# A change to a kernel

A Trainium2 kernel in raw Bass. Each change is traced through the code before it is run; then its result is given, and at the end why.

## The inputs

The reference program's inputs, by name, type and shape:

~~~text
L0_attn_x: float32 [2, 4096, 512]
L0_attn_time_maa_x: float32 [512]
L0_attn_time_maa: float32 [4, 1, 1, 512]
L0_attn_maa_w1: float32 [128, 512]
L0_attn_maa_w2: float32 [4, 32, 512]
L0_attn_decay_w1: float32 [64, 512]
L0_attn_decay_w2: float32 [64, 512]
L0_attn_aaa_w1: float32 [16, 512]
L0_attn_aaa_w2: float32 [16, 512]
L0_attn_kkk_w1: float32 [16, 512]
L0_attn_kkk_w2: float32 [16, 512]
L0_attn_gate_w1: float32 [128, 512]
L0_attn_gate_w2: float32 [128, 512]
L0_attn_ma_w1: float32 [16, 512]
L0_attn_ma_w2: float32 [16, 512]
L0_attn_mk_w1: float32 [16, 512]
L0_attn_mk_w2: float32 [16, 512]
L0_attn_time_decay: float32 [512]
L0_attn_time_faaaa: float32 [512]
L0_attn_time_aaaaa: float32 [512]
L0_attn_time_misc_a: float32 [512]
L0_attn_time_misc_k: float32 [512]
L0_attn_Wr: float32 [512, 512]
L0_attn_Wk: float32 [512, 512]
L0_attn_Wv: float32 [512, 512]
L0_attn_Wo: float32 [512, 512]
L0_attn_ln_w: float32 [512]
L0_attn_ln_b: float32 [512]
L0_ffn_weight_q: int8 [512, 512]
L0_ffn_weight_scale: float32 [512]
L0_ffn_bias: float32 [512]
~~~

## The kernel

This version passes the check below. Parts that the changes do not touch are left out, as marked.

~~~python
from contextlib import ExitStack
import concourse.bass as bass
from concourse import mybir
F32 = mybir.dt.float32
BF16 = mybir.dt.bfloat16
I32 = mybir.dt.int32
ALU = mybir.AluOpType
ACT = mybir.ActivationFunctionType
AX = mybir.AxisListType
P = 128
HS = 32
CHUNK = 32
HALF = CHUNK // 2
TB = 64
# ... lines 15 to 17 left out
KK_FLOOR = 1e-24
# ... lines 19 to 24 left out
def count(i, per_tile, k):
    return i * per_tile + k
def rwkv_ffn_kernel(nc, a, out):
    B, T, C = a["x"].shape
    KB = C // P
    QH = P // HS
    NC = TB // CHUNK
    G = KB * B * NC
    GS = KB * B
    TOK = B * TB
    W = KB * TOK
    NT = T // TB
    assert TOK == P and W == 512 and C % P == 0
    with ExitStack() as ctx:
# ... lines 39 to 42 left out
        w_r, w_k, w_v, w_o = (sb(f"w_{n}", [P, KB, C]) for n in "rkvo")
        w_ffn_int = sb("w_ffn_int", [P, KB, C, 2], I32)
        w_ffn = sb("w_ffn", [P, KB, C], BF16)
        w_maa1 = sb("w_maa1", [P, KB, P])
# ... lines 47 to 50 left out
        w2 = sb("w2", [P, 5, C])
        DEC, AAA, MA, KKK, MK = range(5)
# ... lines 53 to 59 left out
        head_ones = sb("head_ones", [P, P])
# ... lines 61 to 77 left out
        mix = sb("mix", [P, KB, B, TB])
        lo = sb("lo", [P, TOK])
        XWA, XK, XV, XRG = range(4)
        xm = [sb(f"xm_{n}", [P, KB, B, TB]) for n in ("wa", "k", "v", "rg")]
        hid = [sb(f"hid_{n}", [P, TOK]) for n in ("wa", "k", "g")]
        z = sb("z", [P, W])
        sig = sb("sig", [P, W])
        lnsig = sb("lnsig", [P, W])
        cum = sb("cum", [P, W])
        ga, gma, gmk = sb("ga", [P, W]), sb("gma", [P, W]), sb("gmk", [P, W])
        kraw, kk, sq, rn = (sb(n, [P, W]) for n in ("kraw", "kk", "sq", "rn"))
# ... lines 89 to 91 left out
        val = sb("val", [P, W])
        aq = sb("aq", [P, G, 2, CHUNK])
        bt, kt = sb("bt", [P, G, CHUNK]), sb("kt", [P, G, CHUNK])
        spare = w_ffn_int[:].rearrange("p k n two -> p (k n two)").bitcast(F32)
        spare_used = [0]
        def in_spare(groups):
            lo_, hi_ = spare_used[0], spare_used[0] + groups * HS
            assert hi_ <= KB * C * 2
            spare_used[0] = hi_
            return spare[:, lo_:hi_].rearrange("p (g t) -> p g t", t=HS)
# ... lines 102 to 107 stand in the diff
        mt = sb("mt", [P, G, CHUNK])
        et = in_spare(G)
        pt = in_spare(G)
        pw = sb("pw", [P, G, 2, CHUNK])
        rhs_sb = sb("rhs_sb", [P, GS, HS])
        u_sb = sb("u_sb", [P, GS, HS])
        state = [sb(f"state{n}", [P, GS, HS]) for n in range(2)]
# ... lines 115 to 118 left out
        rkv = sb("rkv", [P, W])
# ... lines 120 to 125 left out
        q_bf = sb("q_bf", [P, C], BF16)
        qT = sb("qT", [P, KB, TOK], BF16)
        x2b = sb("x2b", [P, C])
# ... lines 129 to 135 stand in the diff
        pe_turns = sem("pe_turns")
        (p_xT, p_lo, p_xm, p_hid, p_hg, p_z, p_a, p_ma, p_mk, p_k, p_kkk, p_ss, p_v, p_r) = (
            sem(f"p_{n}") for n in "xT lo xm hid hg z a ma mk k kkk ss v r".split())
        (v_st1, v_xn, v_xx, v_mix, v_xm, v_sigc, v_w, v_cum, v_kk, v_ss, v_kkn, v_a, v_b, v_k1,
# ... lines 140 to 142 left out
        (a_carry, a_xT, a_lo, a_hid, a_hg, a_z, a_sig, a_a, a_ma, a_mk, a_k, a_sq, a_lnsig, a_p, a_pinv,
         a_lnss, a_rn, a_ew, a_v, a_r) = (
            sem(f"a_{n}") for n in
            "carry xT lo hid hg z sig a ma mk k sq lnsig p pinv lnss rn ew v r".split())
# ... lines 147 to 156 stand in the diff
        (v_z1, v_z2, v_yg, v_x2, v_st2, v_x2n, v_qs, v_q1, v_q2, v_ffn) = (
            sem(f"v_{n}") for n in "z1 z2 yg x2 st2 x2n qs q1 q2 ffn".split())
        a_yc, a_ysq, a_lnv, a_rstd, a_qT = (sem(f"a_{n}") for n in "yc ysq lnv rstd qT".split())
        g_z3, g_rs2, g_x2b, g_out = (sem(f"g_{n}") for n in "z3 rs2 x2b out".split())
# ... lines 161 to 199 left out
        GH, SH = G // 2, GS // 2
# ... lines 201 to 209 left out
        def singles(bank, n=0):
# ... lines 211 to 258 left out
        def _(pool):
# ... lines 260 to 299 left out
            def add(out_, in0, in1):
# ... lines 301 to 304 left out
            def mixed_inputs(i, first, last):
                for n in range(first, last + 1):
                    pool.wait_ge(v_xm, count(i, 4, n + 1))
                    add(xm[n][:], xm[n][:], xT[:, :, :, 1:]).then_inc(g_xm, 1)
            def key_gate(i):
# ... lines 310 to 330 left out
            def enter(m):
                pool.wait_ge(v_pl, count(m, 1, 1))
                pl = plast[:].unsqueeze(2).to_broadcast([P, G, CHUNK])
# ... lines 334 to 336 left out
            def bonus(m):
                pool.wait_ge(v_q, count(m, 1, 1))
                mul(qk, aq[:, :, 1, :], kt[:]).then_inc(g_qk, 1)
            def decayed_state(m, c, h):
                pool.wait_ge(v_state, count(m, STEPS, step(c, h)))
                s = step_half(h)
                pl = plast[:].rearrange("p (g c) -> p g c", c=NC)[:, s, c:c + 1].to_broadcast([P, SH, HS])
# ... lines 344 to 397 left out
        def _(act):
            def run(out_, in_, func, **kw):
                return nc.scalar.activation(out_, in_, func, **kw)
            def front_transposed(i):
                act.wait_ge(g_xm, count(i, 4, 0))
                act.wait_ge(v_mix, count(i, 1, 0))
                run(xT[:, :, :, 0:1], xT[:, :, :, TB:TB + 1], ACT.Copy).then_inc(a_carry, 1)
                act.wait_ge(a_carry, count(i, 1, 1))
                act.wait_ge(p_xT, count(i, 1, 1))
                run(xT[:, :, :, 1:], fb[0][:].rearrange("p (k b t) -> p k b t", k=KB, b=B),
# ... lines 408 to 417 stand in the diff
                act.wait_ge(p_hg, count(i, 1, 1))
                run(hid[2][:], fb[1][:, 0:TOK], ACT.Tanh).then_inc(a_hg, 1)
# ... lines 420 to 443 stand in the diff
                act.wait_ge(v_ss, count(i, 1, 1))
                run(rn[:], rn[:], ACT.Ln, scale=SS_SCALE).then_inc(a_lnss, 1)
            def exponentials(i):
                act.wait_ge(a_lnss, count(i, 1, 1))
                run(rn[:], rn[:], ACT.Exp, scale=-0.5, bias=ss_shift[:]).then_inc(a_rn, 1)
                act.wait_ge(v_cum, count(i, 1, 1))
                run(pinv[:], cum[:], ACT.Exp, scale=-DECAY_SCALE).then_inc(a_pinv, 1)
                cum_c = cum[:].rearrange("p (g t) -> p g t", t=CHUNK)
                act.wait_ge(v_pl, count(i, 1, 0))
                run(pdec[:, :, 1:], cum_c, ACT.Exp, scale=DECAY_SCALE).then_inc(a_p, 1)
            def key_decay(i):
                act.wait_ge(v_wm, count(i, 1, 1))
                run(z[:], z[:], ACT.Exp).then_inc(a_ew, 1)
            def queries(i):
                act.wait_ge(p_r, count(i, 1, 1))
                act.wait_ge(v_q, count(i, 1, 0))
# ... lines 460 to 466 stand in the diff
                run(pw[:, half(h), 0, :], pairs(rb[h])[:, :, 0, :], ACT.Copy).then_inc(done, 1)
            def power1(m, h):
                act.wait_ge(p_p1, count(m, 2, h + 1))
                run(pw[:, half(h), 0, :], singles(rb[h]), ACT.Copy).then_inc(a_p1, 1)
            def cross(m, h):
                act.wait_ge(p_et, count(m, 2, h + 1))
                run(mt[:, half(h)], singles(rb[h], 1), ACT.Copy).then_inc(a_et, 1)
            def solution(m, c, h):
                act.wait_ge(p_u, count(m, STEPS, step(c, h)))
                run(u_sb[:, step_half(h)], solutions(step_bank(c, h)), ACT.Copy).then_inc(a_u, 1)
            def outputs(m, c, h):
                act.wait_ge(v_snew, count(m, STEPS, step(c, h)))
                act.wait_ge(p_yc, count(m, 1, 0))
                run(y_sb[:].rearrange("p (g c t) -> p g c t", c=NC, t=CHUNK)[:, step_half(h), c, :],
                    step_part(step_bank(c, h), OUT), ACT.Copy).then_inc(a_y, 1)
# ... lines 482 to 489 left out
            def log_variance(n):
                act.wait_ge(p_var, count(n, 1, 1))
                run(gn_rstd[:], ob[:], ACT.Ln, bias=gn_eps[:]).then_inc(a_lnv, 1)
            def inverse_deviation(n):
                act.wait_ge(a_lnv, count(n, 1, 1))
                run(gn_rstd[:], gn_rstd[:], ACT.Exp, scale=-0.5).then_inc(a_rstd, 1)
            def quantised(n):
                act.wait_ge(p_qT, count(n, 1, 1))
                run(qT[:], ob[:].bitcast(BF16)[:, 0:W].rearrange("p (k t) -> p k t", k=KB),
                    ACT.Copy).then_inc(a_qT, 1)
            def tile_step(i, mix=True, project=True, solve=True, finish=True):
# ... lines 501 to 546 stand in the diff
                        solution(m, 0, h)
                    output_gate(m)
                    for h in range(2):
                        outputs(m, 0, h)
# ... lines 551 to 568 stand in the diff
            tile_step(0, solve=False, finish=False)
            tile_step(1, finish=False)
# ... lines 571 to 576 left out
        def _(dve):
            V = nc.vector
            def tt(out_, in0, in1, op):
                return V.tensor_tensor(out_, in0, in1, op)
            def by_chunk(t):
                return t[:].rearrange("p (g t) -> p g t", t=CHUNK)
# ... lines 583 to 603 left out
            def mixed_inputs(i, first, last):
                for n in range(first, last + 1):
                    dve.wait_ge(p_xm, count(i, 4, n + 1))
                    g = (1, 2, 3, 0)[n]
                    bank = fb[MIX_BANK[n]]
                    for k in range(KB):
                        ins = V.scalar_tensor_tensor(
                            xm[n][:, k], bank[:, k * TOK:(k + 1) * TOK].rearrange("p (b t) -> p b t", b=B),
                            maa[:, g, k:k + 1], xx[:, k], ALU.add, ALU.mult)
                    ins.then_inc(v_xm, 1)
# ... lines 614 to 627 stand in the diff
                V.scalar_tensor_tensor(kmod[:], gma[:], -1.0, ga[:], ALU.add, ALU.mult).then_inc(v_k1, 1)
            def key_decay(i):
                dve.wait_ge(a_lnsig, count(i, 1, 1))
                tt(z[:], z[:], lnsig[:], ALU.min).then_inc(v_w, 1)
                dve.wait_ge(v_w, count(i, 1, 1))
                dve.wait_ge(a_mk, count(i, 1, 1))
                V.scalar_tensor_tensor(z[:], z[:], -0.5, gmk[:], ALU.add, ALU.mult).then_inc(v_wm, 1)
            def removal_directions(i):
                dve.wait_ge(a_rn, count(i, 1, 1))
                dve.wait_ge(v_kk, count(i, 1, 1))
                tt(kk[:], kk[:], rn[:], ALU.mult).then_inc(v_kkn, 1)
            def decayed(i):
# ... lines 640 to 644 left out
                V.scalar_tensor_tensor(bt[:], by_chunk(ga), -1.0, by_chunk(pinv), ALU.mult,
                                       ALU.mult).then_inc(v_b, 1)
                dve.wait_ge(a_r, count(i, 1, 1))
                tt(aq[:, :, 1, :], r_raw, pdec[:, :, 1:], ALU.mult).then_inc(v_q, 1)
                dve.wait_ge(g_k4, count(i, 1, 1))
                tt(kt[:], by_chunk(kmod), by_chunk(pinv), ALU.mult).then_inc(v_k, 1)
            def enter(m):
                dve.wait_ge(a_p, count(m, 1, 1))
                V.tensor_copy(plast[:].unsqueeze(2), pdec[:, :, CHUNK:]).then_inc(v_pl, 1)
# ... lines 654 to 659 stand in the diff
                dve.wait_ge(g_bl, count(m, 1, 1))
                V.transpose(pm[:, :, 2, :], bl).then_inc(v_blT, 1)
            def masked(out_, bank, mask):
                return tt(out_.rearrange("p g j t -> p g (j t)"),
# ... lines 664 to 666 left out
            def scores_b(m, h):
                dve.wait_ge(p_sb, count(m, 2, h + 1))
                V.transpose(mt[:, half(h)], pairs(rb[h])[:, :, 0, :]).then_inc(v_mt, 1)
                masked(pm[:, half(h), 0:2, :], rb[h], mask_b).then_inc(v_pm, 1)
            def scores_k(m, h):
                dve.wait_ge(p_sk, count(m, 2, h + 1))
                masked(km[:, half(h), 0:2, :], rb[2 + h], mask_k).then_inc(v_km, 1)
            def transpose_power(m, h, ready, done):
                dve.wait_ge(ready, count(m, 2, h + 1))
                V.transpose(pt[:, half(h)], pw[:, half(h), 0, :]).then_inc(done, 1)
            def add_power(m, h, done):
                tt(pw[:, half(h), 1, :], pairs(rb[h])[:, :, 1, :], pw[:, half(h), 1, :], ALU.add).then_inc(done, 1)
            def half_inverse(m, h):
                dve.wait_ge(p_t3, count(m, 2, h + 1))
                tt(pw[:, half(h), 1, :], singles(rb[h]), pw[:, half(h), 1, :], ALU.add).then_inc(v_t3, 1)
                dve.wait_ge(v_t3, count(m, 2, h + 1))
                V.transpose(pt[:, half(h)], pw[:, half(h), 1, :]).then_inc(v_t3T, 1)
# ... lines 684 to 686 left out
            def right_hand_sides(m, c, h):
                dve.wait_ge(p_rhs, count(m, STEPS, step(c, h)))
                V.transpose(rhs_sb[:, step_half(h)], step_part(step_bank(c, h), RHS)).then_inc(v_rhs, 1)
            def update_state(m, c, h):
                s = step_half(h)
                dve.wait_ge(p_s, count(m, STEPS, step(c, h)))
                V.transpose(s_new[:, s], step_part(step_bank(c, h), NEW)).then_inc(v_snew, 1)
                dve.wait_ge(v_snew, count(m, STEPS, step(c, h)))
                dve.wait_ge(g_sold, count(m, STEPS, step(c, h)))
                tt(state[(c + 1) % 2][:, s], s_new[:, s], s_old[:, s], ALU.add).then_inc(v_state, 1)
# ... lines 697 to 703 stand in the diff
                dve.wait_ge(v_z1, count(n, 1, 1))
                for k in range(KB):
                    c = slice(k * TOK, (k + 1) * TOK)
                    ins = V.tensor_scalar(yc[:, c], yc[:, c], ln_w[:, k:k + 1], ln_b[:, k:k + 1], ALU.mult,
                                          ALU.add)
                ins.then_inc(v_z2, 1)
            def gate_heads(n):
                dve.wait_ge(g_z3, count(n, 1, 1))
                dve.wait_ge(a_g, count(n, 1, 1))
                tt(yc[:], yc[:], gate[:], ALU.mult).then_inc(v_yg, 1)
            def residual(n):
# ... lines 715 to 724 left out
            def quantise(n):
# ... lines 726 to 737 left out
            def feed_forward(n):
                dve.wait_ge(p_ffn, count(n, 1, 1))
                V.scalar_tensor_tensor(o_sb[:], ob[:], qs[:, 1:2], ffn_scale[:], ALU.mult,
                                       ALU.mult).then_inc(v_ffn, 1)
            def tile_step(i, mix=True, project=True, solve=True, finish=True):
                j, m, n = i + 1, i - 1, i - 2
                if solve:
                    enter(m)
                    scores_b(m, 0)
                    token_major_values(m)
                    scores_b(m, 1)
                if mix:
                    norm_input(j)
                if solve:
                    for h in range(2):
                        scores_k(m, h)
                if mix:
                    normalised(j)
                if solve:
                    for h in range(2):
                        transpose_power(m, h, a_p1, v_p1T)
                if project:
                    removal_keys(i)
                if solve:
                    token_major_keys(m)
                    for h in range(2):
                        transpose_power(m, h, a_p2, v_p2T)
                        add_power(m, h, v_t1)
                if project:
                    decay_sums(i)
                if solve:
                    transpose_power(m, 0, a_p3, v_p3T)
                    add_power(m, 0, v_t2)
                if project:
                    key_gate(i)
                if solve:
                    transpose_power(m, 1, a_p3, v_p3T)
                    add_power(m, 1, v_t2)
                if project:
                    key_norm(i)
                if solve:
                    for h in range(2):
                        half_inverse(m, h)
                if mix:
                    shift_mix(j)
                if solve:
                    inverse(m, 0)
                if project:
                    key_decay(i)
                if finish:
                    head_norm(n)
                if solve:
                    inverse(m, 1)
                    for h in range(2):
                        right_hand_sides(m, 0, h)
                if finish:
                    gate_heads(n)
                if mix:
                    mixed_inputs(j, XWA, XWA)
                if solve:
                    bonus(m)
                if project:
                    removal_directions(i)
                if solve:
                    for h in range(2):
                        update_state(m, 0, h)
                if mix:
                    mixed_inputs(j, XK, XK)
                if solve:
                    for h in range(2):
                        right_hand_sides(m, 1, h)
                if finish:
                    residual(n)
                if project:
                    decayed(i)
                if finish:
                    quantise(n)
                if mix:
                    mixed_inputs(j, XV, XV)
                if solve:
                    for h in range(2):
                        update_state(m, 1, h)
                if mix:
                    mixed_inputs(j, XRG, XRG)
                if finish:
                    feed_forward(n)
            dve.wait_ge(loaded, ALL_LOADED)
            dve.wait_ge(const_done, 1)
            V.tensor_copy(w_ffn[:], w_ffn_int[:, :, :, 0])
            for k in range(KB):
                V.tensor_scalar(head_f[:, k, :], head_ones[:], faaaa[:, k:k + 1], None, ALU.mult)
            V.tensor_scalar(head_avg[:], head_ones[:], 1.0 / HS, None, ALU.mult).then_inc(dve_const, 1)
            dve.wait_ge(dve_const, 1)
            tt(head_center[:], ident[:], head_avg[:], ALU.subtract).then_inc(const_done, 1)
# ... lines 832 to 840 left out
        def _(pe):
            mm = nc.tensor.matmul
            def full(bank, weights, x, blocks, n=TOK):
# ... lines 844 to 848 left out
            def second(bank, weights, hidden):
                for o in range(KB):
                    ins = mm(bank[:, o * TOK:(o + 1) * TOK], weights[:, o * P:(o + 1) * P], hidden[:],
                             start=True, stop=True)
                return ins
            def systems(groups):
# ... lines 855 to 918 stand in the diff
            def gate_hidden(i):
                pe.wait_ge(v_rkv, count(i, 1, 0))
                full(fb[1], w_gate1, xm[XRG], [0]).then_inc(p_hg, 1)
# ... lines 922 to 927 stand in the diff
            def bonus(m):
                pe.wait_ge(g_qk, count(m, 1, 1))
# ... lines 930 to 932 left out
                             start=True, stop=True)
                ins.then_inc(p_rk, 1)
# ... lines 935 to 955 stand in the diff
                hold()
# ... lines 957 to 979 stand in the diff
                hold()
                product(h, 0, pt, lambda q, g: pw[q, g, 1, :]).then_inc(p_t3, 1)
            def cross(m, h):
                pe.wait_ge(g_et, count(m, 2, h + 1))
                pe.wait_ge(v_t3, count(m, 2, h + 1))
                hold()
                product(h, 1, et, lambda q, g: pw[q, g, 1, :]).then_inc(p_et, 1)
# ... lines 987 to 991 left out
            def from_values(m, c, h):
                bank = step_bank(c, h)
# ... lines 994 to 1002 left out
            def from_state(m, c, h):
                bank, old = step_bank(c, h), state[c % 2]
# ... lines 1005 to 1010 left out
            def solve_step(m, c, h):
                bank = step_bank(c, h)
# ... lines 1013 to 1019 left out
            def from_solutions(m, c, h):
                bank = step_bank(c, h)
# ... lines 1022 to 1037 left out
            def project_out(n, blocks):
# ... lines 1039 to 1044 left out
            def quantised(n):
# ... lines 1046 to 1050 left out
            def feed_forward(n):
                pe.wait_ge(a_qT, count(n, 1, 1))
                for k in range(KB):
                    ins = mm(ob[:], qT[:, k, :], w_ffn[:, k, :], start=(k == 0), stop=(k == KB - 1))
                ins.then_inc(p_ffn, 1)
# ... lines 1056 to 1197 stand in the diff
            tile_step(0, solve=False, finish=False)
            tile_step(1, finish=False)
# ... lines 1200 to 1236 left out
~~~

## The check

Each version is built for the chip and then run in the instruction-level simulator with its race detector on. The run must end, and the outputs must be finite and agree with the reference within bounds. A version can fail by a data race, a semaphore race, a deadlock, NaN or inf, wrong values, a read of memory that it has not written, or a refusal by the build. The simulator fills memory that was never written with NaN and refuses most reads of bytes that still belong to an earlier tile. The race detector takes semaphore waits and drains, with what follows from them, as order. Queue order serves between TensorE's matmuls and transposes, except in the row-tile case below; on another engine it does not order a compute instruction's write after an earlier compute instruction's read, whatever the distance. It also counts as data races, when nothing orders them, two engines on one PSUM bank and 32-partition quadrant, reads included; two matmuls from different row tiles of one tiling mode into one bank and quadrant; and two Pool instructions in which different Q7 cores both read or both write the same 16 partitions, the cores being counted from each operand's start partition. A wait on an engine's compute instruction covers its earlier compute instructions. Most reads of SBUF or PSUM bytes last written under another tensor's name are refused, padding included.

## Change 1, to the kernel above

~~~diff
--- before.py
+++ after.py
@@ -102,6 +102,7 @@
         plast = sb("plast", [P, G])
         vT = sb("vT", [P, G, HS])
         bl, kl = in_spare(G), in_spare(G)
+        val_kept = in_spare(G)
         qk = in_spare(G)
         pm = sb("pm", [P, G, 3, CHUNK])
         km = sb("km", [P, G, 3, CHUNK])
@@ -129,7 +130,7 @@
         o_sb = sb("o_sb", [P, C])
         banks = [ctx.enter_context(nc.psum_tensor(f"bank{n}", [P, 512], F32)) for n in range(8)]
         fb, ob, rb = banks[:3], banks[3], banks[4:]
-        MIX_BANK = (0, 2, 0, 1)
+        MIX_BANK = (2, 0, 2, 2)
         (loaded, x_loaded, res_loaded, stored, zeroed, pool_const, dve_const, const_done) = (
             sem(n) for n in ("loaded", "x_loaded", "res_loaded", "stored", "zeroed", "pool_const",
                              "dve_const", "const_done"))
@@ -147,10 +148,10 @@
         g_rs1, g_xm, g_k2, g_k3, g_k4, g_b0 = (sem(f"g_{n}") for n in "rs1 xm k2 k3 k4 b0".split())
         (p_sb, p_sk, p_p1, p_p2, p_p3, p_t3, p_et, p_t, p_rhs, p_u, p_s, p_g, p_rk) = (
             sem(f"p_{n}") for n in "sb sk p1 p2 p3 t3 et t rhs u s g rk".split())
-        (v_pl, v_vT, v_blT, v_klT, v_pm, v_mt, v_km, v_p1T, v_t1, v_p2T, v_t2, v_p3T, v_t3, v_t3T, v_t,
+        (v_pl, v_vT, v_kept, v_blT, v_klT, v_pm, v_mt, v_km, v_p1T, v_t1, v_p2T, v_t2, v_p3T, v_t3, v_t3T, v_t,
          v_rhs, v_snew, v_state, v_rkv) = (
             sem(f"v_{n}") for n in
-            "pl vT blT klT pm mt km p1T t1 p2T t2 p3T t3 t3T t rhs snew state rkv".split())
+            "pl vT kept blT klT pm mt km p1T t1 p2T t2 p3T t3 t3T t rhs snew state rkv".split())
         a_p1, a_p2, a_p3, a_et, a_u, a_y, a_g = (sem(f"a_{n}") for n in "p1 p2 p3 et u y g".split())
         g_bl, g_kl, g_qk, g_pt, g_et, g_t0, g_sold = (sem(f"g_{n}") for n in "bl kl qk pt et t0 sold".split())
         p_yc, p_var, p_o, p_qT, p_ffn = (sem(f"p_{n}") for n in "yc var o qT ffn".split())
@@ -408,10 +409,10 @@
                     ACT.Copy).then_inc(a_xT, 1)
             def low_rank(i):
                 act.wait_ge(p_lo, count(i, 1, 1))
-                run(lo[:], fb[2][:, 0:TOK], ACT.Tanh).then_inc(a_lo, 1)
+                run(lo[:], fb[1][:, 0:TOK], ACT.Tanh).then_inc(a_lo, 1)
             def hidden(i, n):
                 act.wait_ge(p_hid, count(i, 2, n + 1))
-                bank = fb[(2, 0)[n]]
+                bank = fb[n]
                 run(hid[n][0:LIN, :], bank[0:LIN, 0:TOK], ACT.Tanh)
                 run(hid[n][LIN:, :], bank[LIN:, 0:TOK], ACT.Identity, bias=one_row[LIN:, :]).then_inc(a_hid, 1)
             def gate_hidden(i):
@@ -420,24 +421,24 @@
             def keys(i):
                 act.wait_ge(p_k, count(i, 1, 1))
                 act.wait_ge(g_k4, count(i, 1, 0))
-                run(kraw[:], fb[2][:], ACT.Copy).then_inc(a_k, 1)
+                run(kraw[:], fb[0][:], ACT.Copy).then_inc(a_k, 1)
             def decay_gate(i):
                 act.wait_ge(p_z, count(i, 1, 1))
-                run(z[:], fb[1][:], ACT.Copy).then_inc(a_z, 1)
-                run(sig[:], fb[1][:], ACT.Sigmoid).then_inc(a_sig, 1)
+                run(z[:], fb[2][:], ACT.Copy).then_inc(a_z, 1)
+                run(sig[:], fb[2][:], ACT.Sigmoid).then_inc(a_sig, 1)
             def squares(i):
                 act.wait_ge(v_kk, count(i, 1, 1))
                 run(sq[:], kk[:], ACT.Square).then_inc(a_sq, 1)
             def a_gate(i):
                 act.wait_ge(p_a, count(i, 1, 1))
                 act.wait_ge(v_b, count(i, 1, 0))
-                run(ga[:], fb[2][:], ACT.Sigmoid).then_inc(a_a, 1)
+                run(ga[:], fb[0][:], ACT.Sigmoid).then_inc(a_a, 1)
             def ma_gate(i):
                 act.wait_ge(p_ma, count(i, 1, 1))
-                run(gma[:], fb[0][:], ACT.Sigmoid).then_inc(a_ma, 1)
+                run(gma[:], fb[1][:], ACT.Sigmoid).then_inc(a_ma, 1)
             def mk_gate(i):
                 act.wait_ge(p_mk, count(i, 1, 1))
-                run(gmk[:], fb[2][:], ACT.Sigmoid).then_inc(a_mk, 1)
+                run(gmk[:], fb[0][:], ACT.Sigmoid).then_inc(a_mk, 1)
             def logarithms(i):
                 act.wait_ge(v_sigc, count(i, 1, 1))
                 run(lnsig[:], lnsig[:], ACT.Ln).then_inc(a_lnsig, 1)
@@ -460,7 +461,7 @@
                 run(r_raw, fb[1][:].rearrange("p (g t) -> p g t", t=CHUNK), ACT.Copy).then_inc(a_r, 1)
             def values(i):
                 act.wait_ge(p_v, count(i, 1, 1))
-                act.wait_ge(v_rkv, count(i, 1, 0))
+                act.wait_ge(v_kept, count(i, 1, 0))
                 run(val[:], fb[2][:], ACT.Copy).then_inc(a_v, 1)
             def power(m, h, ready, done):
                 act.wait_ge(ready, count(m, 2, h + 1))
@@ -501,46 +502,46 @@
                 j, m, n = i + 1, i - 1, i - 2
                 if finish:
                     centred(n)
-                if solve:
-                    for h in range(2):
-                        power1(m, h)
                 if project:
                     keys(i)
                 if solve:
-                    power(m, 0, p_p2, a_p2)
+                    power1(m, 0)
                 if project:
                     squares(i)
                 if solve:
-                    power(m, 1, p_p2, a_p2)
+                    power1(m, 1)
                 if project:
                     decay_gate(i)
                     a_gate(i)
                 if solve:
+                    power(m, 0, p_p2, a_p2)
+                if project:
+                    ma_gate(i)
+                if solve:
+                    power(m, 1, p_p2, a_p2)
+                if project:
+                    mk_gate(i)
+                if solve:
                     power(m, 0, p_p3, a_p3)
-                if project:
-                    ma_gate(i)
+                if finish:
+                    log_variance(n)
+                if project:
+                    logarithms(i)
                 if solve:
                     power(m, 1, p_p3, a_p3)
-                if project:
-                    mk_gate(i)
+                if finish:
+                    inverse_deviation(n)
+                if project:
+                    queries(i)
+                    exponentials(i)
+                    key_decay(i)
+                if solve:
+                    cross(m, 0)
+                    cross(m, 1)
+                if project:
+                    values(i)
                 if mix:
                     front_transposed(j)
-                if finish:
-                    log_variance(n)
-                if project:
-                    logarithms(i)
-                if finish:
-                    inverse_deviation(n)
-                if solve:
-                    cross(m, 0)
-                if project:
-                    exponentials(i)
-                if solve:
-                    cross(m, 1)
-                if project:
-                    key_decay(i)
-                    queries(i)
-                if mix:
                     low_rank(j)
                 if solve:
                     for h in range(2):
@@ -551,18 +552,15 @@
                 if project:
                     gate_hidden(i)
                 if solve:
-                    solution(m, 1, 0)
-                    solution(m, 1, 1)
-                if project:
-                    values(i)
+                    for h in range(2):
+                        solution(m, 1, h)
+                    for h in range(2):
+                        outputs(m, 1, h)
+                if mix:
+                    for h in range(2):
+                        hidden(j, h)
                 if finish:
                     quantised(n)
-                if solve:
-                    for h in range(2):
-                        outputs(m, 1, h)
-                if mix:
-                    for h in range(2):
-                        hidden(j, h)
             act.wait_ge(loaded, ALL_LOADED)
             act.wait_ge(const_done, 2)
             tile_step(-1, project=False, solve=False, finish=False)
@@ -614,14 +612,14 @@
             def removal_keys(i):
                 dve.wait_ge(p_kkk, count(i, 1, 1))
                 dve.wait_ge(a_k, count(i, 1, 1))
-                tt(kk[:], fb[0][:], kraw[:], ALU.add).then_inc(v_kk, 1)
+                tt(kk[:], fb[1][:], kraw[:], ALU.add).then_inc(v_kk, 1)
             def decay_sums(i):
                 dve.wait_ge(a_sig, count(i, 1, 1))
                 V.tensor_scalar(lnsig[:], sig[:], SIG_FLOOR, None, ALU.max).then_inc(v_sigc, 1)
                 V.tensor_tensor_scan(cum[:], chunk_reset[:], sig[:], 0.0, ALU.mult, ALU.add).then_inc(v_cum, 1)
             def key_norm(i):
                 dve.wait_ge(p_ss, count(i, 1, 1))
-                V.tensor_scalar(rn[:], fb[1][:], KK_FLOOR, None, ALU.max).then_inc(v_ss, 1)
+                V.tensor_scalar(rn[:], fb[2][:], KK_FLOOR, None, ALU.max).then_inc(v_ss, 1)
             def key_gate(i):
                 dve.wait_ge(a_ma, count(i, 1, 1))
                 dve.wait_ge(g_k4, count(i, 1, 0))
@@ -654,6 +652,7 @@
             def token_major_values(m):
                 dve.wait_ge(a_v, count(m, 1, 1))
                 V.transpose(vT[:], by_chunk(val)).then_inc(v_vT, 1)
+                V.tensor_copy(val_kept, by_chunk(val)).then_inc(v_kept, 1)
             def token_major_keys(m):
                 dve.wait_ge(g_kl, count(m, 1, 1))
                 V.transpose(km[:, :, 2, :], kl).then_inc(v_klT, 1)
@@ -697,7 +696,7 @@
             def bonus(m):
                 dve.wait_ge(p_rk, count(m, 1, 1))
                 dve.wait_ge(g_z3, count(m, 1, 0))
-                tt(rkv[:], fb[1][:], val[:], ALU.mult).then_inc(v_rkv, 1)
+                tt(by_chunk(rkv), by_chunk(fb[1]), val_kept, ALU.mult).then_inc(v_rkv, 1)
             def head_norm(n):
                 dve.wait_ge(a_rstd, count(n, 1, 1))
                 tt(yc[:], yc[:], gn_rstd[:], ALU.mult).then_inc(v_z1, 1)
@@ -855,64 +854,67 @@
                 return [(n, g, quad(h)) for n, g in groups for h in range(QH)]
             def half_systems(h):
                 return systems([(n, GH * h + n) for n in range(GH)])
+            def part_systems(h, part):
+                return half_systems(h)[part * GH * QH // 2:(part + 1) * GH * QH // 2]
             def step_systems(c, h):
                 return systems([(j, (SH * h + j) * NC + c) for j in range(SH)])
             def hold():
                 pe.sem_inc(pe_turns, 1)
             def transposed_input(i):
                 pe.wait_ge(v_xn, count(i, 1, 1))
-                pe.wait_ge(a_ma, count(i, 1, 0))
+                pe.wait_ge(a_mk, count(i, 1, 0))
                 for k in range(KB):
                     ins = nc.tensor.transpose(fb[0][:, k * TOK:(k + 1) * TOK], xn[:, k * P:(k + 1) * P], ident[:])
                 ins.then_inc(p_xT, 1)
             def low_rank(i):
                 pe.wait_ge(v_mix, count(i, 1, 1))
-                pe.wait_ge(a_mk, count(i, 1, 0))
-                full(fb[2], w_maa1, mix, [0]).then_inc(p_lo, 1)
+                pe.wait_ge(a_r, count(i, 1, 0))
+                full(fb[1], w_maa1, mix, [0]).then_inc(p_lo, 1)
             def mixed_input(i, n):
                 if n == XWA:
                     pe.wait_ge(a_lo, count(i, 1, 1))
+                    pe.wait_ge(a_v, count(i, 1, 0))
+                if n == XV:
+                    pe.wait_ge(v_xm, count(i, 4, XWA + 1))
                 if n == XRG:
-                    pe.wait_ge(a_hg, count(i, 1, 0))
+                    pe.wait_ge(v_xm, count(i, 4, XV + 1))
                 second(fb[MIX_BANK[n]], w_maa2[:, (1, 2, 3, 0)[n], :], lo).then_inc(p_xm, 1)
             def hidden(i, n):
                 x, w = ((xm[XWA], w_hwa), (xm[XK], w_hk))[n]
                 pe.wait_ge(g_xm, count(i, 4, n + 1))
-                if n == 0:
-                    pe.wait_ge(a_v, count(i, 1, 0))
-                else:
-                    pe.wait_ge(v_xm, count(i, 4, XV + 1))
-                full(fb[(2, 0)[n]], w, x, [0]).then_inc(p_hid, 1)
+                if n == 1:
+                    pe.wait_ge(a_hg, count(i, 1, 0))
+                full(fb[n], w, x, [0]).then_inc(p_hid, 1)
             def keys(i, blocks):
                 if blocks[0] == 0:
                     pe.wait_ge(a_hid, count(i, 2, 1))
                     pe.wait_ge(g_xm, count(i, 4, XK + 1))
-                ins = full(fb[2], w_k, xm[XK], blocks)
+                ins = full(fb[0], w_k, xm[XK], blocks)
                 if blocks[-1] == KB - 1:
                     ins.then_inc(p_k, 1)
             def removal_keys(i):
                 pe.wait_ge(a_hid, count(i, 2, 2))
-                second(fb[0], w2[:, KKK, :], hid[1]).then_inc(p_kkk, 1)
+                second(fb[1], w2[:, KKK, :], hid[1]).then_inc(p_kkk, 1)
             def decay_gate(i):
                 pe.wait_ge(v_xm, count(i, 4, XRG + 1))
-                second(fb[1], w2[:, DEC, :], hid[0]).then_inc(p_z, 1)
+                second(fb[2], w2[:, DEC, :], hid[0]).then_inc(p_z, 1)
             def a_gate(i):
                 pe.wait_ge(a_k, count(i, 1, 1))
-                second(fb[2], w2[:, AAA, :], hid[0]).then_inc(p_a, 1)
+                second(fb[0], w2[:, AAA, :], hid[0]).then_inc(p_a, 1)
             def ma_gate(i):
                 pe.wait_ge(v_kk, count(i, 1, 1))
-                second(fb[0], w2[:, MA, :], hid[0]).then_inc(p_ma, 1)
+                second(fb[1], w2[:, MA, :], hid[0]).then_inc(p_ma, 1)
             def key_norm(i):
                 pe.wait_ge(a_sq, count(i, 1, 1))
                 pe.wait_ge(a_sig, count(i, 1, 1))
-                mm(fb[1][:], head_ones[:], sq[:], start=True, stop=True).then_inc(p_ss, 1)
+                mm(fb[2][:], head_ones[:], sq[:], start=True, stop=True).then_inc(p_ss, 1)
             def mk_gate(i):
                 pe.wait_ge(a_a, count(i, 1, 1))
-                second(fb[2], w2[:, MK, :], hid[1]).then_inc(p_mk, 1)
+                second(fb[0], w2[:, MK, :], hid[1]).then_inc(p_mk, 1)
             def queries(i, blocks):
                 if blocks[0] == 0:
                     pe.wait_ge(g_xm, count(i, 4, XRG + 1))
-                    pe.wait_ge(v_ss, count(i, 1, 1))
+                    pe.wait_ge(a_ma, count(i, 1, 1))
                 ins = full(fb[1], w_r, xm[XRG], blocks)
                 if blocks[-1] == KB - 1:
                     ins.then_inc(p_r, 1)
@@ -922,6 +924,7 @@
             def values(i, blocks):
                 if blocks[0] == 0:
                     pe.wait_ge(g_xm, count(i, 4, XV + 1))
+                    pe.wait_ge(v_ss, count(i, 1, 1))
                 ins = full(fb[2], w_v, xm[XV], blocks)
                 if blocks[-1] == KB - 1:
                     ins.then_inc(p_v, 1)
@@ -935,21 +938,26 @@
             def output_gate(m):
                 pe.wait_ge(a_hg, count(m, 1, 1))
                 second(fb[0], w_gate2, hid[2]).then_inc(p_g, 1)
-            def scores(bank, h, keys_):
-                hold()
-                for n, g, q in half_systems(h):
+            def scores(bank, h, part, keys_):
+                for n, g, q in part_systems(h, part):
                     ins = mm(bank[q, 64 * n:64 * n + 64], keys_[q, g, :],
                              aq[q, g].rearrange("p j t -> p (j t)"), start=True, stop=True)
                 return ins
-            def scores_b(m, h):
-                if h == 0:
+            def scores_b(m, h, part):
+                if h == 0 and part == 0:
                     pe.wait_ge(v_q, count(m, 1, 1))
                     pe.wait_ge(a_y, count(m, STEPS, 0))
-                scores(rb[h], h, bt).then_inc(p_sb, 1)
-            def scores_k(m, h):
-                if h == 0:
+                    hold()
+                ins = scores(rb[h], h, part, bt)
+                if part == 1:
+                    ins.then_inc(p_sb, 1)
+            def scores_k(m, h, part):
+                if h == 0 and part == 0:
                     pe.wait_ge(v_k, count(m, 1, 1))
-                scores(rb[2 + h], h, kt).then_inc(p_sk, 1)
+                    hold()
+                ins = scores(rb[2 + h], h, part, kt)
+                if part == 1:
+                    ins.then_inc(p_sk, 1)
             def power1(m, h):
                 pe.wait_ge(g_pt, count(m, 2, h + 1))
                 pe.wait_ge(v_pm, count(m, 2, h + 1))
@@ -957,23 +965,25 @@
                 for n, g, q in half_systems(h):
                     ins = mm(rb[h][q, HS * n:HS * n + HS], pt[q, g, :], pm[q, g, 0, :], start=True, stop=True)
                 ins.then_inc(p_p1, 1)
-            def square_and_apply(m, h, transposed, inverse_so_far, done):
-                pe.wait_ge(transposed, count(m, 2, h + 1))
-                pe.wait_ge(inverse_so_far, count(m, 2, h + 1))
-                hold()
-                for n, g, q in half_systems(h):
+            def square_and_apply(m, h, part, transposed, inverse_so_far, done):
+                if part == 0:
+                    pe.wait_ge(transposed, count(m, 2, h + 1))
+                    pe.wait_ge(inverse_so_far, count(m, 2, h + 1))
+                    hold()
+                for n, g, q in part_systems(h, part):
                     ins = mm(rb[h][q, 64 * n:64 * n + 64], pt[q, g, :],
                              pw[q, g].rearrange("p j t -> p (j t)"), start=True, stop=True)
-                ins.then_inc(done, 1)
+                if part == 1:
+                    ins.then_inc(done, 1)
             def product(h, at, left, right):
                 for n, g, q in half_systems(h):
                     o = (GH * at + n) * HS
                     ins = mm(rb[h][q, o:o + HS], left[q, g, :], right(q, g), start=True, stop=True)
                 return ins
-            def power2(m, h):
-                square_and_apply(m, h, v_p1T, g_t0, p_p2)
-            def power3(m, h):
-                square_and_apply(m, h, v_p2T, v_t1, p_p3)
+            def power2(m, h, part):
+                square_and_apply(m, h, part, v_p1T, g_t0, p_p2)
+            def power3(m, h, part):
+                square_and_apply(m, h, part, v_p2T, v_t1, p_p3)
             def half_inverse(m, h):
                 pe.wait_ge(v_p3T, count(m, 2, h + 1))
                 pe.wait_ge(v_t2, count(m, 2, h + 1))
@@ -1056,142 +1066,152 @@
             def tile_step(i, mix=True, project=True, solve=True, finish=True):
                 j, m, n = i + 1, i - 1, i - 2
                 if solve:
-                    scores_b(m, 0)
+                    scores_b(m, 0, 0)
+                if project:
+                    keys(i, [0])
+                if solve:
+                    scores_b(m, 0, 1)
                 if finish:
                     centre_heads(n)
                 if solve:
-                    scores_b(m, 1)
-                if project:
-                    keys(i, [0])
-                if solve:
-                    scores_k(m, 0)
+                    scores_b(m, 1, 0)
+                    scores_b(m, 1, 1)
                 if project:
                     keys(i, [1])
                 if solve:
-                    scores_k(m, 1)
+                    scores_k(m, 0, 0)
                 if project:
                     keys(i, [2])
                 if solve:
+                    scores_k(m, 0, 1)
+                if project:
+                    keys(i, [3])
+                if solve:
+                    scores_k(m, 1, 0)
+                if project:
+                    removal_keys(i)
+                if solve:
+                    scores_k(m, 1, 1)
+                if project:
+                    decay_gate(i)
+                if solve:
                     power1(m, 0)
-                if project:
-                    keys(i, [3])
                 if finish:
                     head_variance(n)
                 if solve:
                     power1(m, 1)
                 if project:
-                    removal_keys(i)
-                if solve:
-                    power2(m, 0)
-                if project:
-                    decay_gate(i)
-                if solve:
-                    power2(m, 1)
-                if project:
                     a_gate(i)
                 if solve:
-                    power3(m, 0)
+                    power2(m, 0, 0)
                 if project:
                     ma_gate(i)
                 if solve:
-                    power3(m, 1)
+                    power2(m, 0, 1)
                 if project:
                     key_norm(i)
                 if solve:
+                    power2(m, 1, 0)
+                    power2(m, 1, 1)
+                if project:
+                    mk_gate(i)
+                if solve:
+                    power3(m, 0, 0)
+                if project:
+                    queries(i, [0])
+                if solve:
+                    power3(m, 0, 1)
+                if project:
+                    queries(i, [1])
+                if solve:
+                    power3(m, 1, 0)
+                if project:
+                    queries(i, [2])
+                if solve:
+                    power3(m, 1, 1)
                     half_inverse(m, 0)
                 if project:
-                    mk_gate(i)
+                    queries(i, [3])
+                    values(i, [0])
                 if solve:
                     half_inverse(m, 1)
+                if project:
+                    values(i, [1])
+                if solve:
+                    cross(m, 0)
+                if project:
+                    values(i, [2])
+                if solve:
+                    cross(m, 1)
+                if project:
+                    values(i, [3])
                 if mix:
                     transposed_input(j)
-                if project:
-                    queries(i, [0])
-                if solve:
-                    cross(m, 0)
-                if project:
-                    queries(i, [1])
-                if solve:
-                    cross(m, 1)
-                if project:
-                    queries(i, [2])
                 if solve:
                     from_values(m, 0, 0)
-                if project:
-                    queries(i, [3])
+                if mix:
+                    low_rank(j)
                 if solve:
                     inverse(m, 0)
                 if mix:
-                    low_rank(j)
+                    mixed_input(j, XWA)
+                if solve:
+                    from_values(m, 0, 1)
+                if mix:
+                    mixed_input(j, XK)
                 if solve:
                     inverse(m, 1)
-                    from_values(m, 0, 1)
+                    bonus(m)
                     from_state(m, 0, 0)
-                if mix:
-                    mixed_input(j, XWA)
+                if finish:
+                    project_out(n, [0])
                 if solve:
                     from_state(m, 0, 1)
-                if project:
-                    pe.wait_ge(a_r, count(i, 1, 1))
-                if solve:
-                    bonus(m)
+                if finish:
+                    project_out(n, [1])
+                if solve:
+                    from_values(m, 1, 0)
+                if mix:
+                    mixed_input(j, XV)
+                if solve:
                     solve_step(m, 0, 0)
-                if mix:
-                    mixed_input(j, XK)
+                if finish:
+                    project_out(n, [2])
                 if solve:
                     solve_step(m, 0, 1)
-                if mix:
-                    pe.wait_ge(v_xm, count(j, 4, XWA + 1))
-                if solve:
+                    from_values(m, 1, 1)
+                if finish:
+                    project_out(n, [3])
+                if mix:
+                    pe.wait_ge(v_xm, count(j, 4, XK + 1))
+                if solve:
+                    from_solutions(m, 0, 0)
                     output_gate(m)
-                    from_solutions(m, 0, 0)
-                if finish:
-                    project_out(n, [0, 1])
-                if solve:
                     from_solutions(m, 0, 1)
-                if finish:
-                    project_out(n, [2, 3])
-                if solve:
-                    from_values(m, 1, 0)
                 if project:
                     gate_hidden(i)
                 if solve:
-                    from_values(m, 1, 1)
-                if mix:
-                    pe.wait_ge(v_xm, count(j, 4, XK + 1))
-                if project:
-                    values(i, [0])
-                if solve:
                     from_state(m, 1, 0)
-                if project:
-                    values(i, [1])
+                if mix:
+                    mixed_input(j, XRG)
                 if solve:
                     from_state(m, 1, 1)
-                if project:
-                    values(i, [2])
-                if solve:
+                    pe.wait_ge(a_g, count(m, 1, 1))
                     solve_step(m, 1, 0)
-                if project:
-                    values(i, [3])
+                if mix:
+                    hidden(j, 0)
                 if solve:
                     solve_step(m, 1, 1)
-                    pe.wait_ge(a_g, count(m, 1, 1))
-                if mix:
-                    mixed_input(j, XV)
+                if mix:
+                    hidden(j, 1)
                 if solve:
                     from_solutions(m, 1, 0)
                 if finish:
                     quantised(n)
-                if mix:
-                    mixed_input(j, XRG)
                 if solve:
                     from_solutions(m, 1, 1)
-                if mix:
-                    hidden(j, 0)
                 if finish:
                     feed_forward(n)
-                if mix:
-                    hidden(j, 1)
             pe.wait_ge(loaded, ALL_LOADED)
             pe.wait_ge(const_done, 2)
             tile_step(-1, project=False, solve=False, finish=False)
~~~

### Trace

1. The diff, in order.
 - `val_kept = in_spare(G)`: a new view in `w_ffn_int`; it moves `qk`, `et` and `pt` along.
 - `MIX_BANK` goes from (0, 2, 0, 1) to (2, 0, 2, 2).
 - New semaphore `v_kept`.
 - ACT `low_rank`, `hidden`, `keys`, `decay_gate`, `a_gate`, `ma_gate`, `mk_gate`: new `fb` banks. `values` waits `v_kept` in place of `v_rkv`.
 - ACT `tile_step`: reordered. `queries`, `exponentials` and `key_decay` now precede both `cross` calls, `values` and `front_transposed`.
 - DVE `removal_keys` reads `fb[1]`, `key_norm` reads `fb[2]`; `token_major_values` gains a copy; `bonus` reads `val_kept`.
 - PE: `part_systems`, new banks and waits, split `scores` and `square_and_apply`, `tile_step` reordered, the explicit `a_r` wait dropped.
 - DVE `tile_step` is not in the diff.

2. Spare space. `TOK == P` gives B = 2, and W = 512 gives KB = 4, C = 512, NC = 2, G = 16. Each `in_spare(G)` takes 512 floats; `bl, kl, val_kept, qk, et, pt` total 3072, against 4 * 512 * 2 = 4096. Any users among the left-out lines cannot be summed; the printed ones fit.

3. `val_kept` accesses. Written by `V.tensor_copy(val_kept, by_chunk(val))`, read by `tt(by_chunk(rkv), by_chunk(fb[1]), val_kept, ALU.mult)`. All three views are [128, 16, 32], and only one input is in PSUM, as the Trainium skill's PSUM page requires for VectorE. Is the read ordered after the write? `half_inverse` does `dve.wait_ge(v_t3, ...)` on an increment later than the copy, which covers the copy. Is the next tile's write ordered after this read? `update_state` waits `v_snew`, raised by a DVE instruction after `bonus`, before the next tile. The first write follows the `w_ffn_int` read, closed by `dve.wait_ge(dve_const, 1)`.

4. `val` overwrite. `values(i)` waits `v_kept >= i`, raised by tile i-1's copy. Its increment also covers the `V.transpose(vT[:], by_chunk(val))` just before it, and `bonus` no longer reads `val`. This closes.

5. Bank `fb[0]` in step i: `keys` (after `a_hid` 2i+1), `a_gate` (after `a_k`), `mk_gate` (after `a_a`), `transposed_input(j)` (after `a_mk` i+1), then mixed `XK`, reached after `low_rank`'s `v_mix` and `a_lo`. `output_gate(m)` follows the `v_xm` XK+1 wait, and `hidden(j, 0)` follows `pe.wait_ge(a_g, ...)`. In step -1 only the transpose, `XK` and `hidden` run, and `v_xm` for XK guards the last. In the step with no mix, `output_gate` follows `half_inverse`'s `v_p3T`; DVE raised it after `a_p3`, which ACT raises after `mk_gate`. Closed.

6. Bank `fb[1]`: `removal_keys` (after `a_hid` 2i+2), `ma_gate` (`v_kk`), `queries` (`a_ma`), `low_rank(j)` (`a_r`), `bonus(m)` after `a_lo`, `gate_hidden` (`v_rkv`), `hidden(j, 1)` (`a_hg`). With mix false and project true, does `bonus` overwrite queries unread after the dropped wait? Only an `a_et` wait in PE `inverse` would order it, because ACT runs `queries` before `cross`. That body is left out, so this point is not settled by printed lines.

7. Bank `fb[2]`: `decay_gate` (`v_xm` XRG+1), `key_norm` (`a_sig`), `values` (`v_ss`), XWA (`a_v`), XV (`v_xm` XWA+1), XRG (`v_xm` XV+1). Each writer waits for the previous reader. Closed.

8. Split parts. GH * QH = 32 systems, parts 0:16 and 16:32, so n runs 0..3 and 4..7. The increment is on the last matmul of part 1, and matmuls complete in program order by the Trainium skill's TensorE page. Row tile q writes partitions q, so two row tiles never meet in one quadrant here. Closed.

9. ACT order against DVE order, step 0 (`tile_step(0, solve=False, finish=False)`, i = 0, j = 1). ACT runs `keys(0)`, `squares`, `decay_gate`, `a_gate`, `ma_gate`, `mk_gate`, `logarithms`, `queries`, `exponentials`, `key_decay(0)`, `values(0)`, `front_transposed(1)`, `low_rank(1)`. DVE runs `norm_input(1)`, `normalised(1)`, `removal_keys(0)`, `decay_sums(0)`, `key_gate(0)`, `key_norm(0)`, `shift_mix(1)`, `key_decay(0)`.
 Can ACT get past `key_decay(0)`? It executes `act.wait_ge(v_wm, count(i, 1, 1))`, so `v_wm >= 1`. The only printed increment is `V.scalar_tensor_tensor(z[:], z[:], -0.5, gmk[:], ...).then_inc(v_wm, 1)` in DVE `key_decay(0)`, behind `shift_mix(1)`.
 What does `shift_mix(1)` need? Its body is left out, yet its role is fixed by printed lines. ACT `front_transposed(i)` waits `v_mix` for the previous tile before overwriting `xT`, and PE `low_rank` waits `v_mix` for this tile before using `mix`. The shifted mix of tile 1 is thus computed from tile 1's `xT`, filled by the `fb[0]` copy that raises `a_xT`. Without a wait on that copy the passing kernel would race.
 ACT issues this copy only after `key_decay(0)`. So ACT waits for `v_wm` = 1, DVE waits in `shift_mix(1)` for `a_xT` = 2, and the instruction that raises it stands behind ACT's wait. No other engine fills `xT` columns 1 onward in the printed code.

10. Did the order before the change avoid this? It had `front_transposed(j)` before `logarithms`, well ahead of `key_decay(i)`. The PE side needs only `xn` and `a_mk` for `transposed_input(1)`, so that copy could run. The cycle is made by moving the ACT call alone.

11. A second cycle, step 1 (m = 0). DVE has `inverse(m, 0)` before `key_decay(i)`. The PE inverse needs `mt` from ACT `cross(m, 0)`, since `a_et` marks that write. ACT now places both `cross` calls after `key_decay(i)`; formerly `cross(m, 0)` preceded it. ACT would wait for `v_wm`, DVE for `p_t`, PE for `a_et`. The inverse bodies are left out, but the data flow points to the same kind of cycle, independent of `shift_mix`.

12. Could another fault appear before the hang? Step -1 has project false, so ACT runs `front_transposed(0)`, `low_rank(0)`, `hidden(0, 0)` and `hidden(0, 1)`; DVE runs `shift_mix(0)` with no `key_decay`. It completes. Step 0's bank accesses before the stop were closed in steps 5 to 7.

13. Weighing. The bank rotation and the kept copy hold on the printed lines, with one point in step 6 unsettled and late. The ordering fault of step 9 depends on queue order alone, occurs on every schedule, and is met in the first step that has both project and mix. Step 11 repeats it one step later. The forecast is a deadlock between ScalarE at `v_wm` and VectorE in `shift_mix(1)`; the residual doubt lies in the left-out `shift_mix` body.

Verdict before the run: it deadlocks (chance of passing: 4 in 100).

### Result

The version deadlocked.

~~~text
DeadlockException: Deadlock detected!
simulate(): machine quiescent with 13 timeline(s) still parked — deadlock:
  Core 0: DVE waits for ACT, ACT waits for DVE.
  The program has branches, so an instruction said to be still to come may never run.
  Core 0: DVE is stuck at I-1078 (TensorTensor, kernel.py:578): a_xT (Sem141) is 1 and must be >= 2. ACT I-634 (Activation, kernel.py:401) would add 1, but comes 6 instructions after I-625, where ACT is stuck; 2 more instructions would add to it.
  Core 0: ACT is stuck at I-625 (Activation, kernel.py:401): v_wm (Sem137) is 0 and must be >= 1. DVE I-1088 (TensorScalarPtr, kernel.py:632) would add 1, but comes 7 instructions after I-1078, where DVE is stuck; 3 more instructions would add to it.
  Core 0: SP 
~~~

## Trying a fix

Step 9 found this fault: DVE at I-1078 needs a_xT 2 while ACT at I-625 needs v_wm 1; the SP line is cut. A repair must put key_decay before shift_mix on VectorE, keeping the new ScalarE order, and mend crossings that steps with solve or finish would meet later.

~~~diff
--- before.py
+++ after.py
@@ -753,10 +753,9 @@
                 if mix:
                     normalised(j)
+                if project:
+                    removal_keys(i)
                 if solve:
                     for h in range(2):
                         transpose_power(m, h, a_p1, v_p1T)
-                if project:
-                    removal_keys(i)
-                if solve:
                     token_major_keys(m)
                     for h in range(2):
@@ -770,18 +769,16 @@
                 if project:
                     key_gate(i)
+                    key_norm(i)
                 if solve:
                     transpose_power(m, 1, a_p3, v_p3T)
                     add_power(m, 1, v_t2)
-                if project:
-                    key_norm(i)
-                if solve:
                     for h in range(2):
                         half_inverse(m, h)
+                if project:
+                    key_decay(i)
                 if mix:
                     shift_mix(j)
                 if solve:
                     inverse(m, 0)
-                if project:
-                    key_decay(i)
                 if finish:
                     head_norm(n)
@@ -798,9 +795,11 @@
                 if project:
                     removal_directions(i)
+                if mix:
+                    mixed_inputs(j, XK, XK)
                 if solve:
                     for h in range(2):
                         update_state(m, 0, h)
                 if mix:
-                    mixed_inputs(j, XK, XK)
+                    mixed_inputs(j, XV, XV)
                 if solve:
                     for h in range(2):
@@ -812,6 +811,4 @@
                 if finish:
                     quantise(n)
-                if mix:
-                    mixed_inputs(j, XV, XV)
                 if solve:
                     for h in range(2):
@@ -1164,9 +1161,8 @@
                     bonus(m)
                     from_state(m, 0, 0)
+                    from_state(m, 0, 1)
+                    pe.wait_ge(v_rhs, count(m, STEPS, step(0, 1)))
                 if finish:
                     project_out(n, [0])
-                if solve:
-                    from_state(m, 0, 1)
-                if finish:
                     project_out(n, [1])
                 if solve:
~~~

Moving key_decay closes the reported cycle. Moving removal_keys, key_norm, XK and XV closes crossings over v_kk, v_ss and v_xm; the TensorE swap closes a likely one over v_yg. The v_rhs wait keeps the advanced from_values(m, 1, 0) behind VectorE's inverse reads, should they share a bank. Pool's left-out order and the left-out bodies could still hide a cycle or a race, so passing is likely but not certain. Chance of passing: 62 in 100.

The patched version passed the check.

The pass confirms the order as a whole. The reported cycle is cured; the other hunks were not tested alone. The `v_xm` and `v_yg` crossings and the `v_rhs` wait rest partly on left-out PE bodies, and that wait may be more order than needed. In steps with `finish`, `project_out(n, [0])` no longer stands between the `from_state` calls. Moving ACT `front_transposed(j)` ahead of `key_decay(i)` would mend the reported cycle alone. The patched version was not run on a chip.

## Why change 1 failed

The deciding rule comes from the code and the message: an instruction behind a blocked wait on one queue cannot issue. Before the change, ACT issued `front_transposed(j)` ahead of `logarithms(i)` and `key_decay(i)`, which protected the same DVE order.

The Trainium skill's PSUM page calls the ScalarE and VectorE queues strict FIFO, and its hang guide lists unsatisfiable semaphore waits as a cause of hangs. A chip would therefore hang too (not run).

The trace in hindsight. Step 9 decided it. It inferred from printed lines that the left-out `shift_mix` body waits for `a_xT`; the message fits that reading. Step 10 is false in "The PE side needs only `xn` and `a_mk`", said of the order before the change: there `transposed_input` waited `v_xn` and `a_ma`; `a_mk` is the new wait. Its conclusion stands. Step 11 rested on left-out inverse bodies and the failing run did not reach it; the patched version places DVE `key_decay(i)` before `inverse(m, 0)`, so it lacks that second cycle. The trace missed two crossings in `tile_step(1, finish=False)` that the printed lines show: ACT `squares(i)` waits `v_kk` ahead of `power1(m, 1)`, and `logarithms(i)` waits `v_ss` ahead of the second `a_p3`, while DVE had both pairs the other way round. Step 6's open point, `bonus(m)` against `queries(i)` in `fb[1]` without mix, is not settled by the deadlock. The patched version keeps that order of the two on PE and of `queries` before `cross` on ACT, and the checker found no race there.

To carry over. When calls are reordered on one engine's queue while another engine's order stays, check for each moved call that no wait now ahead of it needs an increment that the other engine issues only after waiting, directly or through a third engine, on the moved call's own result.
